# A change to a kernel

A Trainium2 kernel in Tile. Each change is traced through the code before it is run; then its result is given, and at the end why.

## The inputs

From the reference program:

~~~python
kernel_name = 'mk_pixart_resid_d2_seqx_r8_7837e1'
~~~

The reference program's inputs, by name, type and shape:

~~~text
x: float32 [16, 128, 128]
cond_1024: float32 [16, 128]
ctx_1024: float32 [16, 77, 128]
L0_xcond_attn1_wq: float32 [128, 1024]
L0_xcond_attn1_wk: float32 [128, 1024]
L0_xcond_attn1_wv: float32 [128, 1024]
L0_xcond_attn1_wo: float32 [1024, 128]
L0_xcond_attn1_bo: float32 [128]
L0_xcond_attn2_wq: float32 [128, 1024]
L0_xcond_attn2_wk: float32 [128, 1024]
L0_xcond_attn2_wv: float32 [128, 1024]
L0_xcond_attn2_wo: float32 [1024, 128]
L0_xcond_attn2_bo: float32 [128]
L0_xcond_ff_w1: float32 [128, 1024]
L0_xcond_ff_b1: float32 [1024]
L0_xcond_ff_w2: float32 [512, 128]
L0_xcond_ff_b2: float32 [128]
L0_xcond_norm1_w: float32 [128, 256]
L0_xcond_norm1_b: float32 [256]
L0_xcond_norm2_w: float32 [128, 256]
L0_xcond_norm2_b: float32 [256]
L0_xcond_norm3_w: float32 [128, 256]
L0_xcond_norm3_b: float32 [256]
L0_ffn_sg: float32 [352, 128]
L0_ffn_su: float32 [352, 128]
L0_ffn_sd: float32 [128, 352]
L0_ffn_rg: float32 [7, 352, 128]
L0_ffn_ru: float32 [7, 352, 128]
L0_ffn_rd: float32 [7, 128, 352]
L0_ffn_wr: float32 [7, 128]
L0_ffn_rb: float32 [7]
L1_xcond_q_mu: float32 [1, 1, 128]
L1_xcond_q_logsig: float32 [1, 1, 128]
L1_xcond_lnkv_g: float32 [128]
L1_xcond_lnkv_b: float32 [128]
L1_xcond_lnq_g: float32 [128]
L1_xcond_lnq_b: float32 [128]
L1_xcond_lnm_g: float32 [128]
L1_xcond_lnm_b: float32 [128]
L1_xcond_lnp_g: float32 [128]
L1_xcond_lnp_b: float32 [128]
L1_xcond_wk: float32 [128, 128]
L1_xcond_bk: float32 [128]
L1_xcond_wv: float32 [128, 128]
L1_xcond_bv: float32 [128]
L1_xcond_wq: float32 [128, 128]
L1_xcond_bq: float32 [128]
L1_xcond_wu: float32 [128, 128]
L1_xcond_bu: float32 [128]
L1_xcond_w1: float32 [128, 128]
L1_xcond_b1: float32 [128]
L1_xcond_w2: float32 [128, 128]
L1_xcond_b2: float32 [128]
L1_ffn_w_gate: float32 [128, 8]
L1_ffn_b_gate: float32 [8]
L1_ffn_W1: float32 [8, 128, 512]
L1_ffn_b1: float32 [8, 512]
L1_ffn_W2: float32 [8, 512, 128]
L1_ffn_b2: float32 [8, 128]
~~~

## The kernel

This version passes the check below. Parts that the changes do not touch are left out, as marked.

~~~python
import math
from contextlib import ExitStack
import concourse.bass as bass
import concourse.tile as tile
from concourse import mybir
from concourse._compat import with_exitstack
from concourse.ap import dram_disjoint_views
from concourse.masks import make_identity
F32 = mybir.dt.float32
I32 = mybir.dt.int32
AF = mybir.ActivationFunctionType
ALU = mybir.AluOpType
AX = mybir.AxisListType
PSUM = bass.MemoryType.PSUM
P = 128
B = 16
D = 128
NC = 77
H = 16
DH = 64
EX0 = 8
I0 = 352
EX1 = 8
M1 = 512
# ... lines 25 to 31 stand in the diff
    return (pairs + ne * (P - 1)) // P
C_NORM = 0
C_FFB1 = 6
C_LNKV, C_LNQ, C_LNM = 14, 16, 18
C_BK, C_BV, C_BQ, C_B1S = 20, 21, 22, 23
N_COLS = 24
(R_BO1, R_BO2, R_FFB2, R_QMU, R_QLS, R_LNPG, R_LNPB, R_BU, R_B2S) = range(9)
R_COND = 9
# ... lines 40 to 42 left out
def pixart_kernel(
    ctx: ExitStack,
# ... lines 45 to 50 left out
    rows: bass.AP,
    norm_w: bass.AP,
    attn_w: bass.AP,
    glu_w: bass.AP,
    moe0_w: bass.AP,
    slot_w: bass.AP,
    moe1_w: bass.AP,
    gate_w: bass.AP,
    out: bass.AP,
):
    nc = tc.nc
    V, S, G, PE = nc.vector, nc.scalar, nc.gpsimd, nc.tensor
    const = ctx.enter_context(tc.tile_pool(name="const", bufs=1))
# ... lines 64 to 107 stand in the diff
    def scratch(nm, nt):
        z = dram.tile([nt * P, D], F32, name=f"sorted_z{nm}")
        y = dram.tile([nt * P, D], F32, name=f"sorted_y{nm}")
        for j in range(0, nt, 4):
            n = min(4, nt - j)
            dma(out=z[j * P : (j + n) * P, :].rearrange("(k p) d -> p k d", p=P), in_=zero_sb[:, :n, :])
        return z, y
    ident = const.tile([P, P], F32, name="ident")
    make_identity(nc, ident)
    def col(i, p=P):
        return cols_sb[:p, i : i + 1]
# ... lines 119 to 125 stand in the diff
        V.tensor_scalar(ada_sh[:, k, :], pe[:, 1, :], col(C_NORM + 2 * k + 1), None, ALU.add)
    mhalf = const.tile([P, 4], F32, name="mhalf")
    G.memset(mhalf, -0.5)
    def small(nm, tag, p, n, lane):
        return sm.tile([P, 4], F32, name=f"{tag}{nm}", tag=f"{tag}{lane}", bufs=6 if lane == "" else 2)[:p, :n]
    def rsqrt(v, p, n, nm, lane):
        y = small(nm, "y", p, n, lane)
        G.tensor_tensor(y, v, mhalf[:p, :n], ALU.pow)
        return y
    def ln_stats(src, p, n, nm, lane=""):
        st = sm.tile([P, 4, 6], F32, name=f"st{nm}", tag=f"st{lane}", bufs=6 if lane == "" else 2)[:p, :n, :]
        for i in range(n):
            V.bn_stats(st[:, i, :], src[:, i, :])
        me, qe, mo, qo = (st[:, :, k] for k in (1, 2, 4, 5))
        dm, mean, q = (small(nm, k, p, n, lane) for k in ("dm", "mv", "qq"))
        V.tensor_tensor(dm, me, mo, ALU.subtract)
        V.scalar_tensor_tensor(q, qe, D * LN_EPS, qo, ALU.add, ALU.add)
        V.scalar_tensor_tensor(dm, dm, 0.25, dm, ALU.mult, ALU.mult)
        V.scalar_tensor_tensor(q, q, 1.0 / D, dm, ALU.mult, ALU.add)
        rs = rsqrt(q, p, n, nm, lane)
        V.tensor_tensor(mean, me, mo, ALU.add)
        V.tensor_scalar(mean, mean, 0.5, None, ALU.mult)
        return rs, mean
    def normalize(dst, src, rs, mean, n):
        for i in range(n):
# ... lines 151 to 158 stand in the diff
        normalize(dst, src, rs, mean, k)
        for i in range(k, n):
# ... lines 161 to 168 stand in the diff
    def row_add(ap, k, n):
# ... lines 170 to 277 stand in the diff
            V.tensor_scalar(
# ... lines 279 to 287 stand in the diff
            for c in range(n):
                PE.matmul(
# ... lines 290 to 339 stand in the diff
                ps[j] = wide(f"glu{g}_{c}_{j}")
# ... lines 341 to 349 stand in the diff
        m = small(nm, "m", P, 4, lane)
        V.tensor_reduce(m, lg, AX.X, ALU.max)
        V.tensor_tensor(oh, lg, m.unsqueeze(2).to_broadcast([P, 4, ne]), ALU.is_equal)
        desc = srow[:, 23 - ne : 23].unsqueeze(1).to_broadcast([P, 4, ne])
        V.tensor_tensor(oh, oh, desc, ALU.mult)
        f = small(nm, "f", P, 4, lane)
        V.tensor_reduce(f, oh, AX.X, ALU.max)
# ... lines 357 to 368 stand in the diff
        out=before, in_=before, compare_op=ALU.is_gt, fill=0.0, base=0, pattern=[[1, P]], channel_multiplier=-1
    )
    ones = rt.tile([P, P], F32, name="ones")
    G.memset(ones, 1.0)
    NTM = n_tiles(2 * PARTS[0][1] * P, EX0 - 1)
    tile0 = rt.tile([P, NTM], F32, name="tile0")
    G.iota(tile0, pattern=[[P, NTM]], base=0, channel_multiplier=0, allow_small_or_imprecise_dtypes=True)
    w_issue = []
    class Routed:
        def __init__(self, kind, part, ne, nk, w, w0):
            self.nm = nm = f"{kind}{part}_"
            self.part, self.ne, self.nk, self.w, self.w0 = part, ne, nk, w, w0
            self.b0, self.nb = PARTS[part]
# ... lines 382 to 388 stand in the diff
            self.wk = self.tile([P, nk, nb], "wk")
            V.memset(self.any[:, nb, :], 0.0)
            V.memset(self.cum[:, 0, :], 0.0)
        def tile(self, shape, tag, dt=F32):
            return rt.tile(shape, dt, name=f"{tag}{self.nm}", tag=f"{tag}{self.part}")
        def group(self, i):
            return slice(4 * i, 4 * i + 4)
        def normed(self, i, nm):
            g = self.b0 // 4 + i
            rg = r[:, 4 * g : 4 * g + 4, :]
# ... lines 399 to 405 stand in the diff
        def count(self, i):
            for b in range(4 * i, 4 * i + 4):
# ... lines 408 to 414 stand in the diff
            V.tensor_scalar(ci, pr[:, nb, :], float(P - 1), None, ALU.add)
            V.tensor_scalar(ci, ci, 7, 7, ALU.logical_shift_right, ALU.logical_shift_left)
            sc = [rt.tile([P, 16], F32, name=f"sc{nm}{k}", tag=f"sc{k}") for k in range(4)]
            for t in sc:
                V.memset(t[:, :8], 0.0)
            V.tensor_copy(sc[0][:, 8 : 8 + ne], ci)
            for k in range(3):
                V.tensor_tensor(
                    sc[k + 1][:, 8 : 8 + ne], sc[k][:, 8 : 8 + ne], sc[k][:, 8 - (1 << k) : 8 + ne - (1 << k)], ALU.add
                )
            ends, starts = sc[3][:, 8 : 8 + ne], sc[3][:, 7 : 7 + ne]
            past = rt.tile([P, NTM, 8], F32, name=f"past{nm}", tag="past")[:1, :nt, :ne]
            V.tensor_tensor(
                past, tile0[:1, :nt].unsqueeze(2).to_broadcast([1, nt, ne]),
                ends[:1].unsqueeze(1).to_broadcast([1, nt, ne]), ALU.is_ge,
            )
            te = rt.tile([1, NTM], F32, name=f"te{nm}", tag="te")[:, :nt]
# ... lines 432 to 435 left out
            at = rt.tile([P, nb, ne], F32, name=f"at{nm}", tag="at")
# ... lines 437 to 440 left out
            self.slot = self.tile([P, nk * nb], "slot", I32)
            V.tensor_copy(self.slot, sl.rearrange("p k b -> p (k b)"))
            self.ws = []
        def weights(self):
# ... lines 445 to 448 left out
            with tc.issue_after(w_issue[-1]) if w_issue else ExitStack():
# ... lines 450 to 452 left out
                w_issue.append(dma(out=w[:, : self.w.shape[1]], in_=self.w[bass.ds(row, P), :]).ins)
            self.ws.append(w)
        def scatter(self):
            for _ in range(WBUFS - 1):
                self.weights()
            nb = self.nb
            views = dram_disjoint_views(self.sz, self.nk * nb)
            for n in range(self.nk * nb):
                G.indirect_dma_start(
                    out=views[n], out_offset=bass.IndirectOffsetOnAxis(ap=self.slot[:, n : n + 1], axis=0),
                    in_=self.z[:, n % nb, :], in_offset=None,
                )
        def tiles(self, up, down):
            nt, zs, zT, acts = self.nt, {}, {}, {}
# ... lines 467 to 473 stand in the diff
                    )
                PE.transpose(t, zs[0][:, j % 4, :], ident)
                zT[j] = ph.tile([P, P], F32, name=f"zTn{self.nm}{j}", tag="zTn", bufs=3)
                S.copy(zT[j], t)
            def finish(j):
                y = psX.tile([P, D], F32, name=f"yn{self.nm}{j}", tag="x")
                ys = ph.tile([P, D], F32, name=f"ys{self.nm}{j}", tag="ysn", bufs=4)
                down(self.ws[j], acts[j], y, ys)
                self.weights()
                nc.scalar.dma_start(out=self.sy[j * P : (j + 1) * P, :], in_=ys)
            turn(0, psX.tile([P, P], F32, name=f"tn{self.nm}", tag="x"))
# ... lines 485 to 494 left out
        def combine(self, i):
            for b in range(4 * i, 4 * i + 4):
                for k in range(self.nk):
                    yb = ph.tile([P, D], F32, name=f"yg{self.nm}{b}_{k}", tag="ygn", bufs=4)
                    n = k * self.nb + b
                    G.indirect_dma_start(
                        out=yb, out_offset=None, in_=self.sy,
                        in_offset=bass.IndirectOffsetOnAxis(ap=self.slot[:, n : n + 1], axis=0),
                    )
                    rb = r[:, self.b0 + b, :]
                    V.scalar_tensor_tensor(rb, yb, self.wk[:, k, b : b + 1], rb, ALU.mult, ALU.add)
    def moe0_route(R, i):
        nm, gs, g = f"{R.nm}{i}", R.group(i), R.b0 // 4 + i
        zT = R.normed(i, nm)
        ne = EX0 - 1
        lg = router(g, zT, 0, ne, 0, nm)
        m1 = one_hot_max(lg, ne, f"a{nm}", R.oh[:, 0, gs, :], g)
# ... lines 512 to 518 left out
        V.tensor_tensor(th, m1, m2, ALU.subtract)
        S.activation(th, th, AF.Tanh, scale=0.5)
        V.tensor_scalar(R.wk[:, 0, gs], th, 0.5, 0.5, ALU.mult, ALU.add)
        V.tensor_scalar(R.wk[:, 1, gs], th, -0.5, 0.5, ALU.mult, ALU.add)
        return zT
    def silu_gate(a, gate, up, nm, n):
        th = ph.tile([P, 512], F32, name=f"th{nm}", tag="gate")[:, :n]
        S.activation(th, gate, AF.Tanh, scale=0.5)
        gs = ph.tile([P, 512], F32, name=f"gs{nm}", tag="gate2")[:, :n]
        V.scalar_tensor_tensor(gs, th, 1.0, gate, ALU.add, ALU.mult)
# ... lines 529 to 543 stand in the diff
        ps = []
        for j in range(2):
            ps.append(wide(f"gu{nm}_{j}"))
            for c in range(3):
                k = j * IP + c * P
# ... lines 549 to 555 stand in the diff
        for c in range(3):
            PE.matmul(
                y, lhsT=a[:, c * P : (c + 1) * P], rhs=w[:, 2 * IP + c * D : 2 * IP + (c + 1) * D],
                start=(c == 0), stop=(c == 2),
            )
        S.copy(ys, y)
# ... lines 562 to 588 stand in the diff
            vu[:, b0 : b0 + 4, 0:D], pu[:NC], brow[:NC, R_BU, :].unsqueeze(1).to_broadcast([NC, 4, D]), ALU.add
# ... lines 590 to 598 stand in the diff
        rs, mean = ln_stats(rg, P, 4, f"n{g}", g)
        normalize(sl, rg, rs, mean, 4)
        V.tensor_tensor(sl, sl, eqs.unsqueeze(1).to_broadcast([P, 4, D]), ALU.mult)
# ... lines 602 to 628 stand in the diff
                pl[:, i, :], lhsT=skT[:, b * NC : (b + 1) * NC], rhs=qT[:, i * P : (i + 1) * P], start=True, stop=True
            )
        mx = small(nm, "smx", NC, 4, g)
        V.tensor_reduce(mx, pl, AX.X, ALU.max)
        e = work(g, f"se{nm}", [P, 4, P])[:NC]
        V.tensor_tensor(e, pl, mx.unsqueeze(2).to_broadcast([NC, 4, P]), ALU.subtract)
        S.activation(e, e, AF.Exp, scale=SC)
        ri = small(nm, "sri", NC, 4, g)
        V.tensor_reduce(ri, e, AX.X, ALU.add)
        V.reciprocal(ri, ri)
        for i in range(4):
            G.tensor_scalar(e[:, i, :], e[:, i, :], ri[:, i : i + 1], 1e-8, ALU.mult, ALU.add)
        return e
# ... lines 642 to 648 stand in the diff
            ri = small(f"{nm}_{h}", "sru", P, 2, g)
            V.reciprocal(ri, pu[:, :, D])
            for i in range(2):
                sl = slots[:, b0 + 2 * h + i, :]
                V.scalar_tensor_tensor(sl, pu[:, i, 0:D], ri[:, i : i + 1], sl, ALU.mult, ALU.add)
    def slot_mlp_in(it, g):
        return slot_norm_t(g, f"m{it}_{g}", C_LNM)
# ... lines 656 to 672 stand in the diff
        rs, mean = ln_stats(sl, P, 4, f"p{it}_{g}", g)
        normalize_on(sl, sl, rs, mean, 4, 0, f"p{it}_{g}", g)
        for k, op in ((R_LNPG, ALU.mult), (R_LNPB, ALU.add)):
            V.tensor_tensor(sl, sl, brow[:, k, :].unsqueeze(1).to_broadcast([P, 4, D]), op)
    def moe1_route(R, i):
        nm, gs, g = f"{R.nm}{i}", R.group(i), R.b0 // 4 + i
        zT = R.normed(i, nm)
        lg = router(g, zT, 7, EX1, 7, nm)
        m = one_hot_max(lg, EX1, nm, R.oh[:, 0, gs, :], g)
        V.tensor_copy(R.any[:, gs, :], R.oh[:, 0, gs, :])
        R.count(i)
        ex = sm.tile([P, 4, 8], F32, name=f"ex{nm}", tag=f"lg2{g}", bufs=1)
        V.tensor_tensor(ex, lg, m.unsqueeze(2).to_broadcast([P, 4, EX1]), ALU.subtract)
        S.activation(ex, ex, AF.Exp)
        pm = R.wk[:, 0, gs]
        V.tensor_reduce(pm, ex, AX.X, ALU.add)
        V.reciprocal(pm, pm)
    def moe1_up(w, zT, nm):
        acts = []
        for j in range(2):
            ps = wide(f"h1{nm}_{j}")
            spare = ps[:, 3 * P :]
# ... lines 695 to 701 stand in the diff
                    S.activation(a[:, c, :], src, AF.Relu, bias=w[:, b1 : b1 + 1])
                else:
                    V.tensor_scalar(a[:, c, :], src, w[:, b1 : b1 + 1], 0.0, ALU.add, ALU.max)
                acts.append(a[:, c, :])
            if j == 0:
                yield spare
        yield acts
    def moe1_down(w, a, y, ys):
# ... lines 710 to 716 stand in the diff
        gs = range(b0 // 4, (b0 + nb) // 4)
        for g in gs:
            slot_init(g)
        for it in range(T_SLOTS):
            qs = {g: slot_query(it, g) for g in gs}
            es = {g: slot_attend(it, g, qs[g]) for g in gs}
            hs = {}
            for g in gs:
                slot_update(it, g, es[g])
                hs[g] = slot_mlp_in(it, g)
            for g in gs:
                slot_mlp(it, g, hs[g])
            for g in gs:
                slot_close(it, g)
# ... lines 731 to 740 stand in the diff
        R.scatter()
        return z
# ... lines 743 to 765 stand in the diff
    for p in range(2):
        for i in range(PARTS[p][1] // 4):
            m1[p].combine(i)
            b0 = PARTS[p][0] + 4 * i
            dma(out=outr[:, b0 : b0 + 4, :], in_=r[:, b0 : b0 + 4, :])
def _layout(a):
    import numpy as np
    cat = np.concatenate
    def chunks(w):
        return cat(np.split(w, w.shape[0] // P, axis=0), axis=1)
# ... lines 776 to 782 left out
    rows = cat(
# ... lines 784 to 800 left out
        for w1, w2, b1, b2 in zip(*[a["L1_ffn_" + n] for n in ("W1", "W2", "b1", "b2")])
# ... lines 802 to 817 left out
def kernel(**inputs):
# ... lines 819 to 825 left out
    for name, v in _layout({k: _np.asarray(v) for k, v in inputs.items()}).items():
        v = _np.ascontiguousarray(v)
        arrays[f"in_{name}_dram"] = v
        args.append(nc.dram_tensor(f"in_{name}_dram", v.shape, _mybir.dt.from_np(v.dtype), kind="ExternalInput").ap())
    args.append(nc.dram_tensor("out_0_dram", (B, P, D), _mybir.dt.float32, kind="ExternalOutput").ap())
# ... lines 831 to 834 left out
~~~

## The check

Each version is built for the chip and then run in the instruction-level simulator with its race detector on. The run must end, and the outputs must be finite and agree with the reference within bounds. A version can fail by a data race, a semaphore race, a deadlock, NaN or inf, wrong values, a read of memory that it has not written, or a refusal by the build. The simulator fills memory that was never written with NaN and refuses most reads of bytes that still belong to an earlier tile. Tile gives a tile its slot at its first write; tiles of one tag take their slots in the order in which the code first writes them, while other ready work may be reordered; a deadlock over slots is found when the kernel is built.

## Change 1, to the kernel above

~~~diff
--- before.py
+++ after.py
@@ -25,7 +25,7 @@
 T_SLOTS = 3
 LN_EPS = 1e-5
 PARTS = ((0, 12), (12, 4))
-WBUFS = 6
+WBUFS = 4
 WT = 1156
 IP = 384
 def n_tiles(pairs, ne):
@@ -64,44 +64,59 @@
     sm = ctx.enter_context(tc.tile_pool(name="sm", bufs=6))
     zp = ctx.enter_context(tc.tile_pool(name="zp", bufs=2))
     att_ctx = ExitStack()
-    psS = att_ctx.enter_context(tc.tile_pool(name="psS", bufs=2, space=PSUM))
-    psT = att_ctx.enter_context(tc.tile_pool(name="psT", bufs=2, space=PSUM))
-    psM = att_ctx.enter_context(tc.tile_pool(name="psM", bufs=2, space=PSUM))
-    x0 = const.tile([P, B, D], F32, name="x0")
     r = const.tile([P, B, D], F32, name="r")
     cols_sb = const.tile([P, N_COLS], F32, name="cols_sb")
     condT = const.tile([P, B], F32, name="condT")
-    attc = att_ctx.enter_context(tc.tile_pool(name="attc", bufs=1))
-    normw = attc.tile([P, 6, D], F32, name="normw")
-    ctxT = attc.tile([P, B * NC], F32, name="ctxT")
     brow = const.tile([P, 9, D], F32, name="brow")
     srow = const.tile([P, 23], F32, name="srow")
     gluw = const.tile([P, 12, D], F32, name="gluw")
     slotw = const.tile([P, 6, D], F32, name="slotw")
     gatew = const.tile([P, 15], F32, name="gatew")
     wsh = const.tile([P, 3 * IP], F32, name="wsh")
+    ccond = const.tile([B, D], F32, name="ccond")
     xr = x.rearrange("b s d -> s b d")
     dma = nc.sync.dma_start
-    wpool = att_ctx.enter_context(tc.tile_pool(name="w", bufs=4))
-    def load_w(src, n, name):
-        t = wpool.tile([P, n], F32, name=name, tag="w")
-        dma(out=t, in_=src)
-        return t
-    dma(out=x0[:, 0:2, :], in_=xr[:, 0:2, :])
+    class Attention:
+        def __init__(self, part, es, ring):
+            self.part, self.ring = part, ring
+            self.b0, self.nb = PARTS[part]
+            self.sb = es.enter_context(tc.tile_pool(name=f"att{part}", bufs=ring, reuse_waits="tile"))
+            px, tag = (self.sb, "x0") if part == 0 else (zp, "x")
+            self.x = px.tile([P, self.nb, D], F32, name=f"x{part}", tag=tag, bufs=part + 1)
+            self.ctxT = self.sb.tile([P, self.nb * NC], F32, name=f"ctxT{part}", bufs=1)
+            self.w = []
+        def load_x(self, b, n):
+            b0 = self.b0 + b
+            dma(out=self.x[:, b : b + n, :], in_=xr[:, b0 : b0 + n, :])
+        def load_ctx(self):
+            dma(out=self.ctxT, in_=ctx_feat[:, self.b0 * NC : (self.b0 + self.nb) * NC])
+        def load_w(self, k):
+            t = self.sb.tile([P, 2048], F32, name=f"wa{self.part}_{k}", tag=f"w{k % 2}")
+            dma(out=t, in_=attn_w[k])
+            self.w.append(t)
+    att = Attention(0, att_ctx, 2)
+    normw = att.sb.tile([P, 6, D], F32, name="normw", bufs=1)
+    att.load_x(0, 2)
     dma(out=cols_sb, in_=cols)
     dma(out=condT, in_=cond_t)
     dma(out=normw, in_=norm_w.rearrange("p (k d) -> p k d", d=D))
-    w_att = [load_w(attn_w[0], 2048, "wa0"), load_w(attn_w[1], 2048, "wa1")]
+    att.load_w(0)
+    att.load_w(1)
     dma(out=brow, in_=rows[0, 0 : 9 * D].partition_broadcast(P).rearrange("p (k d) -> p k d", d=D))
     dma(out=srow, in_=rows[0, R_SMALL * D : N_ROWS].partition_broadcast(P))
-    for b in range(2, B, 2):
-        dma(out=x0[:, b : b + 2, :], in_=xr[:, b : b + 2, :])
-    dma(out=ctxT, in_=ctx_feat)
-    w_att += [load_w(attn_w[2], 2048, "wa2"), load_w(attn_w[3], 2048, "wa3")]
+    for b in range(2, PARTS[0][1], 2):
+        att.load_x(b, 2)
+    att.load_ctx()
+    att.load_w(2)
+    att.load_w(3)
     dma(out=gluw, in_=glu_w.rearrange("p (k d) -> p k d", d=D))
     dma(out=gatew, in_=gate_w)
     dma(out=wsh, in_=moe0_w[0:P, :])
     dma(out=slotw, in_=slot_w.rearrange("p (k d) -> p k d", d=D))
+    dma(out=ccond, in_=rows[0, R_COND * D : (R_COND + B) * D].rearrange("(b d) -> b d", d=D))
+    att.psS = att_ctx.enter_context(tc.tile_pool(name="psS", bufs=2, space=PSUM))
+    att.psT = att_ctx.enter_context(tc.tile_pool(name="psT", bufs=2, space=PSUM))
+    att.psM = att_ctx.enter_context(tc.tile_pool(name="psM", bufs=2, space=PSUM))
     dram = ctx.enter_context(tc.tile_pool(name="dram", bufs=1, space=bass.MemoryType.DRAM))
     zero_sb = zp.tile([P, 4, D], F32, name="zero_sb", tag="z")
     G.memset(zero_sb, 0.0)
@@ -119,7 +134,7 @@
     ada_sc = const.tile([P, 3, B], F32, name="ada_sc")
     ada_sh = const.tile([P, 3, B], F32, name="ada_sh")
     for k in range(3):
-        pe = psM.tile([P, 2, B], F32, name=f"ada{k}", tag="mm")
+        pe = att.psM.tile([P, 2, B], F32, name=f"ada{k}", tag="mm")
         for j in range(2):
             PE.matmul(pe[:, j, :], lhsT=normw[:, 2 * k + j, :], rhs=condT, start=True, stop=True)
         V.tensor_scalar(ada_sc[:, k, :], pe[:, 0, :], col(C_NORM + 2 * k), 1.0, ALU.add, ALU.add)
@@ -151,8 +166,6 @@
             V.tensor_scalar(
                 dst[:, i, :], src[:, i, :], mean[:, i : i + 1], rs[:, i : i + 1], ALU.subtract, ALU.mult
             )
-    def t_tag(g):
-        return "t"
     def normalize_on(dst, src, rs, mean, n, k, nm, lane):
         nmr = small(nm, "nmr", P, n - k, lane)
         V.scalar_tensor_tensor(nmr, mean[:, k:n], -1.0, rs[:, k:n], ALU.mult, ALU.mult)
@@ -161,8 +174,7 @@
             S.activation(
                 dst[:, i, :], src[:, i, :], AF.Identity, bias=nmr[:, i - k : i - k + 1], scale=rs[:, i : i + 1]
             )
-    def transpose_n(z, p, n, nm, g=0):
-        t = psT.tile([P, 4, P], F32, name=f"t{nm}", tag=t_tag(g))
+    def transpose_n(z, p, n, t):
         for i in range(n):
             PE.transpose(t[:, i, :p], z[:, i, :], ident[:p, :p])
         return t
@@ -170,108 +182,154 @@
         G.tensor_tensor(ap, ap, brow[:, k, :].unsqueeze(1).to_broadcast([P, n, D]), ALU.add)
     GB = 2
     GT = GB * P
-    def attn_prologue(g, ap_):
-        ph, gi = divmod(g, B // GB)
-        b0 = gi * GB
+    def attn_query_key(A, ph, gi):
+        b0 = A.b0 + gi * GB
+        nm = f"{A.part}_{ph}_{gi}"
         rg = r[:, b0 : b0 + GB, :]
-        z = zp.tile([P, 4, D], F32, name=f"za{g}", tag="z")
+        z = zp.tile([P, 4, D], F32, name=f"za{nm}", tag="z")[:, :GB, :]
         if ph == 0:
-            xg = x0[:, b0 : b0 + GB, :]
-            rs, mean = ln_stats(xg, P, GB, f"i{g}")
+            xg = A.x[:, gi * GB : gi * GB + GB, :]
+            rs, mean = ln_stats(xg, P, GB, f"i{nm}", A.lane)
             normalize(rg, xg, rs, mean, GB)
-        rs, mean = ln_stats(rg, P, GB, f"j{g}")
+        rs, mean = ln_stats(rg, P, GB, f"j{nm}", A.lane)
         normalize(z, rg, rs, mean, GB)
         row_add(rg, R_BO1 if ph == 0 else R_BO2, GB)
-        t = transpose_n(z, P, GB, f"a{g}")
-        hT = zp.tile([P, 512], F32, name=f"ha{g}", tag="h")
+        t = transpose_n(z, P, GB, A.bank("t", [P, 4, P], f"ta{nm}"))
+        hT = zp.tile([P, 512], F32, name=f"ha{nm}", tag="h")[:, :GT]
         for i in range(GB):
             b = b0 + i
             S.activation(
                 hT[:, i * P : (i + 1) * P], t[:, i, :], AF.Identity,
                 bias=ada_sh[:, ph, b : b + 1], scale=ada_sc[:, ph, b : b + 1],
             )
-        hT = hT[:, :GT]
         nk = P if ph == 0 else NC
-        kvT = hT if ph == 0 else ctxT[:, b0 * NC : (b0 + GB) * NC]
-        wqk, wvo = w_att[2 * ph], w_att[2 * ph + 1]
-        qT = ap_.tile([P, 8, GT], F32, name=f"q{g}", tag="q")
-        kT = ap_.tile([P, 8, GT], F32, name=f"k{g}", tag="k")
-        v = ap_.tile([P, GB, H, DH], F32, name=f"v{g}", tag="v")
+        kvT = hT if ph == 0 else A.ctxT[:, gi * GB * NC : (gi + 1) * GB * NC]
+        wqk, wvo = A.w[2 * ph], A.w[2 * ph + 1]
+        qT = A.sb.tile([P, 8, GT], F32, name=f"q{nm}", tag="q")
+        kT = A.sb.tile([P, 8, GT], F32, name=f"k{nm}", tag="k")
         for dst, src, w0, n in ((qT, hT, 0, GT), (kT, kvT, 1024, GB * nk)):
             for c in range(0, 8, 2):
-                pq = psM.tile([P, 2, 256], F32, name=f"pq{g}_{w0}_{c}", tag="mm")
+                pq = A.bank("mm", [P, 2, 256], f"pq{nm}_{w0}_{c}")
                 for j in range(2):
                     w = w0 + (c + j) * P
                     PE.matmul(pq[:, j, :n], lhsT=wqk[:, w : w + P], rhs=src, start=True, stop=True)
                 S.copy(dst[:, c : c + 2, :n], pq[:, :, :n])
-        for i in range(GB):
-            for hh in range(2):
-                pv = psM.tile([P, 8, DH], F32, name=f"pv{g}_{i}_{hh}", tag="mm")
-                PE.matmul(
-                    pv[:nk].rearrange("p h d -> p (h d)"), lhsT=kvT[:, i * nk : (i + 1) * nk],
-                    rhs=wvo[:, hh * 512 : (hh + 1) * 512], start=True, stop=True,
-                )
-                S.copy(v[:nk, i, hh * 8 : (hh + 1) * 8, :], pv[:nk])
-        return dict(ph=ph, b0=b0, nk=nk, qT=qT, kT=kT, v=v, wo=wvo, g=g)
-    def scores(st, i, hg, ap_):
-        nk, nm = st["nk"], f"{st['g']}_{i}_{hg}"
-        ps = psS.tile([P, 2, 512], F32, name=f"s{nm}", tag="s")
+        return dict(b0=b0, nk=nk, qT=qT, kT=kT, kvT=kvT, w=wvo, nm=nm)
+    def attn_value(A, st, i):
+        nk, nm = st["nk"], f"{st['nm']}_{i}"
+        st["v", i] = v = A.sb.tile([P, H, DH], F32, name=f"v{nm}", tag="v", bufs=A.vbufs)
+        for hh in range(2):
+            pv = A.bank("mm", [P, 8, DH], f"pv{nm}_{hh}")
+            PE.matmul(
+                pv[:nk].rearrange("p h d -> p (h d)"), lhsT=st["kvT"][:, i * nk : (i + 1) * nk],
+                rhs=st["w"][:, hh * 512 : (hh + 1) * 512], start=True, stop=True,
+            )
+            S.copy(v[:nk, hh * 8 : (hh + 1) * 8, :], pv[:nk])
+    def scores(A, st, i, hg):
+        nk, nm = st["nk"], f"{st['nm']}_{i}_{hg}"
+        pairs = A.scores(nm)
         for j in range(4):
             for par in range(2):
                 h0, c = par * DH, 4 * hg + j
                 PE.matmul(
-                    ps[:, par, j * nk : (j + 1) * nk],
+                    pairs[par // (2 // len(pairs))][:, par % (2 // len(pairs)), j * nk : (j + 1) * nk],
                     lhsT=st["qT"][h0 : h0 + DH, c, i * P : (i + 1) * P],
                     rhs=st["kT"][h0 : h0 + DH, c, i * nk : (i + 1) * nk],
                     start=True, stop=True,
                 )
-        pv = ps[:, :, : 4 * nk].rearrange("p a (j k) -> p a j k", k=nk)
-        mx = sm.tile([P, 2, 4], F32, name=f"mx{nm}", tag="mx")
-        V.tensor_reduce(mx, pv, AX.X, ALU.max)
-        e = ap_.tile([P, 2, 4, P], F32, name=f"e{nm}", tag="e", bufs=4)[:, :, :, :nk]
-        V.tensor_tensor(e, pv, mx.unsqueeze(3).to_broadcast([P, 2, 4, nk]), ALU.subtract)
-        S.activation(e, e, AF.Exp, scale=1.0 / math.sqrt(DH))
-        ri = sm.tile([P, 2, 4], F32, name=f"ri{nm}", tag="ri")
-        V.tensor_reduce(ri, e, AX.X, ALU.add)
-        V.reciprocal(ri, ri)
-        G.tensor_tensor(e, e, ri.unsqueeze(3).to_broadcast([P, 2, 4, nk]), ALU.mult)
-        return e
-    def attend_t(st, i, hg, e, ap_):
-        nk, nm = st["nk"], f"{st['g']}_{i}_{hg}"
-        eT = ap_.tile([P, 2, 4, P], F32, name=f"eT{nm}", tag="eT", bufs=3)
+        n = 2 // len(pairs)
+        out = []
+        for k, ps in enumerate(pairs):
+            pv = ps[:, :, : 4 * nk].rearrange("p a (j k) -> p a j k", k=nk)
+            mx = sm.tile([P, 2, 4], F32, name=f"mx{nm}_{k}", tag=f"mx{A.lane}")[:, :n]
+            V.tensor_reduce(mx, pv, AX.X, ALU.max)
+            e = A.sb.tile([P, n, 4, P], F32, name=f"e{nm}_{k}", tag="e", bufs=A.ebufs)[:, :, :, :nk]
+            V.tensor_tensor(e, pv, mx.unsqueeze(3).to_broadcast([P, n, 4, nk]), ALU.subtract)
+            S.activation(e, e, AF.Exp, scale=1.0 / math.sqrt(DH))
+            ri = sm.tile([P, 2, 4], F32, name=f"ri{nm}_{k}", tag=f"ri{A.lane}")[:, :n]
+            V.tensor_reduce(ri, e, AX.X, ALU.add)
+            V.reciprocal(ri, ri)
+            G.tensor_tensor(e, e, ri.unsqueeze(3).to_broadcast([P, n, 4, nk]), ALU.mult)
+            out += [e[:, a] for a in range(n)]
+        return out
+    def attend_t(A, st, i, hg, e):
+        nk, nm = st["nk"], f"{st['nm']}_{i}_{hg}"
+        out = []
         for par in range(2):
-            t = psT.tile([P, 4, P], F32, name=f"te{nm}_{par}", tag="t")
+            t = A.bank("t", [P, 4, P], f"te{nm}_{par}")
             for j in range(4):
-                PE.transpose(t[:nk, j, :], e[:, par, j, :], ident)
-            (S.copy if par == 0 else V.tensor_copy)(eT[:nk, par], t[:nk])
-        return eT
-    def attend_v(st, i, hg, eT, oT):
-        nk, nm = st["nk"], f"{st['g']}_{i}_{hg}"
-        po = psM.tile([P, 4, P], F32, name=f"po{nm}", tag="mm")
+                PE.transpose(t[:nk, j, :], e[par][:, j, :], ident)
+            eT = A.sb.tile([P, 4, P], F32, name=f"eT{nm}_{par}", tag="eT", bufs=4)
+            (S.copy if par == 0 else V.tensor_copy)(eT[:nk], t[:nk])
+            out.append(eT)
+        return out
+    def attend_v(A, st, i, hg, eT, oT):
+        nk = st["nk"]
+        po = A.bank("mm", [P, 4, P], f"po{st['nm']}_{i}_{hg}")
         for j in range(4):
             for par in range(2):
                 PE.matmul(
-                    po[par * DH : (par + 1) * DH, j, :], lhsT=st["v"][:nk, i, 8 * hg + 2 * j + par, :],
-                    rhs=eT[:nk, par, j, :], start=True, stop=True,
+                    po[par * DH : (par + 1) * DH, j, :], lhsT=st["v", i][:nk, 8 * hg + 2 * j + par, :],
+                    rhs=eT[par][:nk, j, :], start=True, stop=True,
                 )
         (S.copy if hg == 0 else V.tensor_copy)(oT[:, 4 * hg : 4 * hg + 4, :], po)
-    def attn_project(st, i, oT):
+    def attn_project(A, st, i, oT):
         b = st["b0"] + i
-        y = psM.tile([P, D], F32, name=f"ya{st['g']}_{i}", tag="mm")
+        y = A.bank("mm", [P, D], f"ya{st['nm']}_{i}")
         for c in range(8):
             PE.matmul(
-                y, lhsT=oT[:, c, :], rhs=st["wo"][:, 1024 + c * D : 1024 + (c + 1) * D],
+                y, lhsT=oT[:, c, :], rhs=st["w"][:, 1024 + c * D : 1024 + (c + 1) * D],
                 start=(c == 0), stop=(c == 7),
             )
         V.tensor_tensor(r[:, b, :], y, r[:, b, :], ALU.add)
-    def norm_t(g, nm):
+    def attentions(A):
+        groups = [(ph, gi) for ph in range(2) for gi in range(A.nb // GB)]
+        units = [(n, i) for n in range(len(groups)) for i in range(GB)]
+        states = {}
+        def prepare(n):
+            if n < len(groups):
+                while len(A.w) < 2 * groups[n][0] + 2:
+                    A.load_w(len(A.w))
+                states[n] = attn_query_key(A, *groups[n])
+                if A.ring == 2:
+                    for i in range(GB):
+                        attn_value(A, states[n], i)
+        prepare(0)
+        e_next = [scores(A, states[0], 0, hg) for hg in range(2)]
+        late = None
+        for n, (g, i) in enumerate(units):
+            st, e, e_next = states[g], e_next, []
+            if i == 2 - A.ring:
+                prepare(g + 1)
+            nxt = units[n + 1] if n + 1 < len(units) else None
+            oT = A.sb.tile([P, 8, P], F32, name=f"oT{A.part}_{g}_{i}", tag="oT")
+            if A.ring == 2:
+                if nxt:
+                    e_next = [scores(A, states[nxt[0]], nxt[1], hg) for hg in range(2)]
+                eT = [attend_t(A, st, i, hg, e[hg]) for hg in range(2)]
+                if late:
+                    attn_project(A, *late)
+                for hg in range(2):
+                    attend_v(A, st, i, hg, eT[hg], oT)
+            else:
+                attn_value(A, st, i)
+                for hg in range(2):
+                    if nxt:
+                        e_next.append(scores(A, states[nxt[0]], nxt[1], hg))
+                    eT = attend_t(A, st, i, hg, e[hg])
+                    if late and hg == 0:
+                        attn_project(A, *late)
+                    attend_v(A, st, i, hg, eT, oT)
+            late = (st, i, oT)
+        attn_project(A, *late)
+    def glu_prologue(g):
         rg = r[:, 4 * g : 4 * g + 4, :]
-        rs, mean = ln_stats(rg, P, 4, nm)
-        z = zp.tile([P, 4, D], F32, name=f"z{nm}", tag="z")
+        rs, mean = ln_stats(rg, P, 4, f"gl{g}", g)
+        z = zp.tile([P, 4, D], F32, name=f"zgl{g}", tag="z")
         normalize(z, rg, rs, mean, 4)
-        return transpose_n(z, P, 4, nm, g)
-    def glu_prologue(g):
-        t = norm_t(g, f"gl{g}")
+        xg = zp.tile([P, 4, D], F32, name=f"xg{g}", tag="x")
+        dma(out=xg, in_=xr[:, 4 * g : 4 * g + 4, :])
+        t = transpose_n(z, P, 4, lane(g, [P, 4, P], f"tgl{g}"))
         hT = zp.tile([P, 512], F32, name=f"hg{g}", tag="h")
         for i in range(4):
             b = 4 * g + i
@@ -279,9 +337,8 @@
                 hT[:, i * P : (i + 1) * P], t[:, i, :], ada_sc[:, 2, b : b + 1], ada_sh[:, 2, b : b + 1],
                 ALU.mult, ALU.add,
             )
-        rg = r[:, 4 * g : 4 * g + 4, :]
         row_add(rg, R_FFB2, 4)
-        G.tensor_tensor(rg, rg, x0[:, 4 * g : 4 * g + 4, :], ALU.add)
+        G.tensor_tensor(rg, rg, xg, ALU.add)
         return hT
     def token_major(y, lhs, rhs, n):
         for t in range(4):
@@ -290,50 +347,24 @@
                     y[:, t, :], lhsT=lhs(c)[:, t * P : (t + 1) * P], rhs=rhs(c),
                     start=(c == 0), stop=(c == n - 1),
                 )
-    NG = 2 * B // GB
-    ap_ = att_ctx.enter_context(tc.tile_pool(name="att", bufs=2))
-    if True:
-        units = [(g, i) for g in range(NG) for i in range(GB)]
-        states = {0: attn_prologue(0, ap_)}
-        e_next = [scores(states[0], 0, hg, ap_) for hg in range(2)]
-        late = None
-        glu_h = {}
-        for n, (g, i) in enumerate(units):
-            if i == 0:
-                if g + 1 < NG:
-                    states[g + 1] = attn_prologue(g + 1, ap_)
-                else:
-                    glu_h[0] = glu_prologue(0)
-            e = e_next
-            if n + 1 < len(units):
-                g1, i1 = units[n + 1]
-                e_next = [scores(states[g1], i1, hg, ap_) for hg in range(2)]
-            oT = ap_.tile([P, 8, P], F32, name=f"oT{g}_{i}", tag="oT")
-            eT = [attend_t(states[g], i, hg, e[hg], ap_) for hg in range(2)]
-            if late:
-                attn_project(*late)
-            for hg in range(2):
-                attend_v(states[g], i, hg, eT[hg], oT)
-            late = (states[g], i, oT)
-        attn_project(*late)
+    att.lane, att.ebufs, att.vbufs = "", 4, 4
+    att.bank = lambda tag, shape, nm: (att.psT if tag == "t" else att.psM).tile(shape, F32, name=nm, tag=tag)
+    att.scores = lambda nm: [att.psS.tile([P, 2, 512], F32, name=f"s{nm}", tag="s")]
+    attentions(att)
     att_ctx.close()
-    psS = ctx.enter_context(tc.tile_pool(name="psS2", bufs=3, space=PSUM))
-    psX = ctx.enter_context(tc.tile_pool(name="psX", bufs=1, space=PSUM))
-    psT = psM = ctx.enter_context(tc.tile_pool(name="psL", bufs=1, space=PSUM))
-    def t_tag(g):
-        return f"mm{g}"
+    psS = ctx.enter_context(tc.tile_pool(name="psS2", bufs=2, space=PSUM, reuse_waits="tile"))
+    psX = ctx.enter_context(tc.tile_pool(name="psX", bufs=1, space=PSUM, reuse_waits="tile"))
+    psL = ctx.enter_context(tc.tile_pool(name="psL", bufs=1, space=PSUM, reuse_waits="tile"))
+    def lane(g, shape, nm):
+        return psL.tile(shape, F32, name=nm, tag=f"mm{g}", bufs=1 if g < 3 else 2)
     def wide(nm):
         return psS.tile([P, 512], F32, name=nm, tag="s")
-    ph = ctx.enter_context(tc.tile_pool(name="ph", bufs=2))
-    wt = ctx.enter_context(tc.tile_pool(name="wt", bufs=WBUFS))
-    rt = ctx.enter_context(tc.tile_pool(name="rt", bufs=1))
-    slp = ctx.enter_context(tc.tile_pool(name="slp", bufs=1))
-    ctxn = slp.tile([NC, B, D], F32, name="ctxn")
-    dma(out=ctxn, in_=ctx_tok.rearrange("b n d -> n b d"))
-    cb = slp.tile([1, B, D], F32, name="cb")
-    dma(out=cb, in_=rows[0:1, R_COND * D : (R_COND + B) * D].rearrange("p (b d) -> p b d", d=D))
+    ph = ctx.enter_context(tc.tile_pool(name="ph", bufs=2, reuse_waits="tile"))
+    wt = ctx.enter_context(tc.tile_pool(name="wt", bufs=WBUFS, reuse_waits="tile"))
+    rt = ctx.enter_context(tc.tile_pool(name="rt", bufs=1, reuse_waits="tile"))
+    slp = ctx.enter_context(tc.tile_pool(name="slp", bufs=1, reuse_waits="tile"))
     def glu_body(g, hT):
-        u = ph.tile([P, 4, 512], F32, name=f"u{g}", tag="act")
+        u = [ph.tile([P, 512], F32, name=f"u{g}_{c}", tag="act", bufs=5) for c in range(4)]
         for c in range(4):
             ps = {}
             for j in (1, 0):
@@ -341,9 +372,9 @@
                 PE.matmul(ps[j], lhsT=gluw[:, 4 * j + c, :], rhs=hT, start=True, stop=True)
             ge = ph.tile([P, 512], F32, name=f"ge{g}_{c}", tag="gate")
             S.activation(ge, ps[1], AF.Gelu, bias=col(C_FFB1 + 4 + c))
-            V.scalar_tensor_tensor(u[:, c, :], ps[0], col(C_FFB1 + c), ge, ALU.add, ALU.mult)
+            V.scalar_tensor_tensor(u[c], ps[0], col(C_FFB1 + c), ge, ALU.add, ALU.mult)
         y = psX.tile([P, 4, D], F32, name=f"yg{g}", tag="x")
-        token_major(y, lambda c: u[:, c, :], lambda c: gluw[:, 8 + c, :], 4)
+        token_major(y, lambda c: u[c], lambda c: gluw[:, 8 + c, :], 4)
         rg = r[:, 4 * g : 4 * g + 4, :]
         V.tensor_tensor(rg, y, rg, ALU.add)
     def one_hot_max(lg, ne, nm, oh, lane):
@@ -357,12 +388,13 @@
         V.tensor_tensor(oh, oh, f.unsqueeze(2).to_broadcast([P, 4, ne]), ALU.is_equal)
         return m
     def router(i, zT, w0, ne, bias0, nm):
-        pl = psM.tile([P, 4, 8], F32, name=f"pl{nm}", tag=t_tag(i))
+        pl = lane(i, [P, 4, 8], f"pl{nm}")
         for t in range(4):
             PE.matmul(pl[:, t, :ne], lhsT=zT[:, t * P : (t + 1) * P], rhs=gatew[:, w0 : w0 + ne], start=True, stop=True)
         lg = sm.tile([P, 4, 8], F32, name=f"lg{nm}", tag=f"lg{i}", bufs=1)[:, :, :ne]
         V.tensor_tensor(lg, pl[:, :, :ne], srow[:, bias0 : bias0 + ne].unsqueeze(1).to_broadcast([P, 4, ne]), ALU.add)
         return lg
+    slots = slp.tile([P, B, D], F32, name="slots")
     before = rt.tile([P, P], F32, name="before")
     G.memset(before, 1.0)
     G.affine_select(
@@ -382,7 +414,7 @@
             nb = self.nb
             self.nt = n_tiles(nk * nb * P, ne)
             self.sz, self.sy = scratch(nm, self.nt)
-            self.z = self.tile([P, nb, D], "z")
+            self.z = slots[:, self.b0 : self.b0 + nb, :]
             self.oh = self.tile([P, nk, nb, ne], "oh")
             self.any = self.tile([P, nb + 1, ne], "any")
             self.cum = self.tile([P, nb + 1, ne], "cum")
@@ -399,7 +431,7 @@
             rs, mean = ln_stats(rg, P, 4, nm, g)
             z = self.z[:, self.group(i), :]
             normalize(z, rg, rs, mean, 4)
-            t = transpose_n(z, P, 4, nm, g)
+            t = transpose_n(z, P, 4, lane(g, [P, 4, P], f"t{nm}"))
             zT = rt.tile([P, 512], F32, name=f"zT{nm}", tag="zT", bufs=3)
             S.copy(zT, t.rearrange("p a b -> p (a b)"))
             return zT
@@ -408,7 +440,7 @@
                 V.tensor_tensor(self.cum[:, b + 1, :], self.cum[:, b, :], self.any[:, b, :], ALU.add)
         def sort(self):
             nm, ne, nk, nt, nb = self.nm, self.ne, self.nk, self.nt, self.nb
-            pr = psM.tile([P, nb + 1, ne], F32, name=f"rank{nm}", tag=t_tag(self.b0 // 4))
+            pr = lane(self.b0 // 4, [P, nb + 1, ne], f"rank{nm}")
             PE.matmul(pr, lhsT=before, rhs=self.any, start=True, stop=False)
             PE.matmul(pr, lhsT=ones, rhs=self.cum, start=False, stop=True)
             ci = rt.tile([P, ne], I32, name=f"ci{nm}", tag="ci")
@@ -467,7 +499,7 @@
             def turn(j, t):
                 if j % 4 == 0:
                     n = min(4, nt - j)
-                    zs[0] = rt.tile([P, 4, D], F32, name=f"zs{self.nm}{j}", tag="zs", bufs=3)
+                    zs[0] = rt.tile([P, 4, D], F32, name=f"zs{self.nm}{j}", tag="zs", bufs=2)
                     dma(
                         out=zs[0][:, :n, :],
                         in_=self.sz[j * P : (j + n) * P, :].rearrange("(k p) d -> p k d", p=P),
@@ -529,15 +561,15 @@
         V.scalar_tensor_tensor(a, gs, 0.5, up, ALU.mult, ALU.mult)
     def moe0_shared(R, i, zT):
         g = R.b0 // 4 + i
-        a = ph.tile([P, 3, 512], F32, name=f"ma{g}", tag="act")
+        a = [ph.tile([P, 512], F32, name=f"ma{g}_{c}", tag="act", bufs=5) for c in range(3)]
         for c in range(3):
             ps = [wide(f"gu{g}_{c}_{j}") for j in range(2)]
             for j in range(2):
                 w = j * IP + c * P
                 PE.matmul(ps[j], lhsT=wsh[:, w : w + P], rhs=zT, start=True, stop=True)
-            silu_gate(a[:, c, :], ps[0], ps[1], f"s{g}_{c}", 512)
+            silu_gate(a[c], ps[0], ps[1], f"s{g}_{c}", 512)
         y = psX.tile([P, 4, D], F32, name=f"ym{g}", tag="x")
-        token_major(y, lambda c: a[:, c, :], lambda c: wsh[:, 2 * IP + c * D : 2 * IP + (c + 1) * D], 3)
+        token_major(y, lambda c: a[c], lambda c: wsh[:, 2 * IP + c * D : 2 * IP + (c + 1) * D], 3)
         rg = r[:, 4 * g : 4 * g + 4, :]
         V.tensor_tensor(rg, y, rg, ALU.add)
     def moe0_up(w, zT, nm):
@@ -549,7 +581,7 @@
                 PE.matmul(ps[j][:, c * P : (c + 1) * P], lhsT=w[:, k : k + P], rhs=zT, start=True, stop=True)
             if j == 0:
                 yield ps[0][:, IP:]
-        a = ph.tile([P, IP], F32, name=f"a{nm}", tag="acts", bufs=3)
+        a = ph.tile([P, IP], F32, name=f"a{nm}", tag="acts", bufs=4)
         silu_gate(a, ps[0][:, :IP], ps[1][:, :IP], nm, IP)
         yield a
     def moe0_down(w, a, y, ys):
@@ -562,27 +594,27 @@
     W_K, W_V, W_Q, W_U, W_1, W_2 = range(6)
     skT = slp.tile([P, B * NC], F32, name="skT")
     vu = slp.tile([NC, B, D + 1], F32, name="vu")
-    slots = slp.tile([P, B, D], F32, name="slots")
     eqs = slp.tile([P, D], F32, name="eqs")
     def slot_context(g):
         b0, n = 4 * g, 4 * NC
-        cg = ctxn[:, b0 : b0 + 4, :]
+        cg = slp.tile([NC, 4, D], F32, name=f"ctx{g}", tag="ctx")
+        dma(out=cg, in_=ctx_tok.rearrange("b n d -> n b d")[:, b0 : b0 + 4, :])
         rs, mean = ln_stats(cg, NC, 4, f"c{g}", g)
         z = zp.tile([P, 4, D], F32, name=f"zc{g}", tag="z")[:NC]
         normalize(z, cg, rs, mean, 4)
-        t = transpose_n(z, NC, 4, f"c{g}", g)
+        t = transpose_n(z, NC, 4, lane(g, [P, 4, P], f"tc{g}"))
         xT = zp.tile([P, 512], F32, name=f"hc{g}", tag="h")[:, :n]
         V.tensor_scalar(
             xT.rearrange("p (b n) -> p b n", n=NC), t[:, :, :NC], col(C_LNKV), col(C_LNKV + 1), ALU.mult, ALU.add
         )
-        pk = psM.tile([P, 512], F32, name=f"pk{g}", tag=t_tag(g))
+        pk = lane(g, [P, 512], f"pk{g}")
         PE.matmul(pk[:, :n], lhsT=slotw[:, W_K, :], rhs=xT, start=True, stop=True)
         V.tensor_scalar(skT[:, b0 * NC : b0 * NC + n], pk[:, :n], col(C_BK), None, ALU.add)
-        pv = psM.tile([P, 512], F32, name=f"pvs{g}", tag=t_tag(g))
+        pv = lane(g, [P, 512], f"pvs{g}")
         PE.matmul(pv[:, :n], lhsT=slotw[:, W_V, :], rhs=xT, start=True, stop=True)
         vT = ph.tile([P, 512], F32, name=f"vT{g}", tag="gate")[:, :n]
         V.tensor_scalar(vT, pv[:, :n], col(C_BV), None, ALU.add)
-        pu = psM.tile([P, 4, D], F32, name=f"pu{g}", tag=t_tag(g))
+        pu = lane(g, [P, 4, D], f"pu{g}")
         for i in range(4):
             PE.matmul(pu[:NC, i, :], lhsT=vT[:, i * NC : (i + 1) * NC], rhs=slotw[:, W_U, :], start=True, stop=True)
         V.tensor_tensor(
@@ -590,9 +622,9 @@
         )
     def slot_prologue():
         G.memset(vu[:, :, D : D + 1], 1.0)
-        G.tensor_tensor(cb, cb, brow[:1, R_B2S, :].unsqueeze(1).to_broadcast([1, B, D]), ALU.add)
+        G.tensor_tensor(ccond, ccond, brow[:B, R_B2S, :], ALU.add)
         S.activation(eqs, brow[:, R_QLS, :], AF.Exp)
-        for g in range(4):
+        for g in range(3):
             slot_context(g)
     def slot_init(g):
         sl, rg = slots[:, 4 * g : 4 * g + 4, :], r[:, 4 * g : 4 * g + 4, :]
@@ -602,27 +634,27 @@
         row_add(sl, R_QMU, 4)
     SC = math.sqrt(D)
     def work(g, nm, shape=(P, 512)):
-        return spool.tile(list(shape), F32, name=nm, tag=f"w{g}")
+        return spools[g // 3].tile(list(shape), F32, name=nm, tag=f"w{g}")
     def slot_norm_t(g, nm, c):
         sl = slots[:, 4 * g : 4 * g + 4, :]
         rs, mean = ln_stats(sl, P, 4, nm, g)
         z = work(g, f"z{nm}", [P, 4, D])
         normalize_on(z, sl, rs, mean, 4, 2, nm, g)
-        t = transpose_n(z, P, 4, nm, g)
+        t = transpose_n(z, P, 4, lane(g, [P, 4, P], f"t{nm}"))
         hT = work(g, f"h{nm}")
         S.activation(hT, t.rearrange("p a b -> p (a b)"), AF.Identity, bias=col(c + 1), scale=col(c))
         return hT
     def slot_query(it, g):
         nm = f"q{it}_{g}"
         hT = slot_norm_t(g, nm, C_LNQ)
-        pq = psM.tile([P, 512], F32, name=f"p{nm}", tag=t_tag(g))
+        pq = lane(g, [P, 512], f"p{nm}")
         PE.matmul(pq, lhsT=slotw[:, W_Q, :], rhs=hT, start=True, stop=True)
         qT = work(g, f"qs{nm}")
         S.activation(qT, pq, AF.Identity, bias=col(C_BQ))
         return qT
     def slot_attend(it, g, qT):
         nm, b0 = f"{it}_{g}", 4 * g
-        pl = psM.tile([P, 4, P], F32, name=f"pls{nm}", tag=t_tag(g))[:NC]
+        pl = lane(g, [P, 4, P], f"pls{nm}")[:NC]
         for i in range(4):
             b = b0 + i
             PE.matmul(
@@ -642,7 +674,7 @@
     def slot_update(it, g, e):
         nm, b0 = f"{it}_{g}", 4 * g
         for h in range(2):
-            pu = psM.tile([P, 2, D + 1], F32, name=f"su{nm}_{h}", tag=t_tag(g))
+            pu = lane(g, [P, 2, D + 1], f"su{nm}_{h}")
             for i in range(2):
                 k = 2 * h + i
                 PE.matmul(pu[:, i, :], lhsT=e[:, k, :], rhs=vu[:, b0 + k, :], start=True, stop=True)
@@ -656,17 +688,15 @@
     def slot_mlp(it, g, hT):
         nm = f"{it}_{g}"
         sl = slots[:, 4 * g : 4 * g + 4, :]
-        p1 = psM.tile([P, 512], F32, name=f"p1{nm}", tag=t_tag(g))
+        p1 = lane(g, [P, 512], f"p1{nm}")
         PE.matmul(p1, lhsT=slotw[:, W_1, :], rhs=hT, start=True, stop=True)
         ge = work(g, f"sge{nm}")
         S.activation(ge, p1, AF.Gelu, bias=col(C_B1S))
-        y = psM.tile([P, 4, D], F32, name=f"ys{nm}", tag=t_tag(g))
-        PE.matmul(
-            y.rearrange("p a d -> p (a d)"), lhsT=ones[:1, :],
-            rhs=cb[:, 4 * g : 4 * g + 4, :].rearrange("p a d -> p (a d)"), start=True, stop=False,
-        )
+        y = lane(g, [P, 4, D], f"ys{nm}")
         for t in range(4):
-            PE.matmul(y[:, t, :], lhsT=ge[:, t * P : (t + 1) * P], rhs=slotw[:, W_2, :], start=False, stop=(t == 3))
+            b = 4 * g + t
+            PE.matmul(y[:, t, :], lhsT=ident[:B, b : b + 1].to_broadcast([B, P]), rhs=ccond, start=True, stop=False)
+            PE.matmul(y[:, t, :], lhsT=ge[:, t * P : (t + 1) * P], rhs=slotw[:, W_2, :], start=False, stop=True)
         V.tensor_tensor(sl, y, sl, ALU.add)
     def slot_close(it, g):
         sl = slots[:, 4 * g : 4 * g + 4, :]
@@ -695,7 +725,7 @@
             for c in range(2):
                 k = (2 * j + c) * P
                 PE.matmul(ps[:, c * P : (c + 1) * P], lhsT=w[:, k : k + P], rhs=zT, start=True, stop=True)
-            a = ph.tile([P, 2, P], F32, name=f"a{nm}_{j}", tag=f"acts{j}", bufs=3)
+            a = ph.tile([P, 2, P], F32, name=f"a{nm}_{j}", tag="acts", bufs=4)
             for c in range(2):
                 src, b1 = ps[:, c * P : (c + 1) * P], 2 * M1 + 2 * j + c
                 if j == 0:
@@ -710,7 +740,7 @@
         for c in range(4):
             PE.matmul(y, lhsT=a[c], rhs=w[:, M1 + c * D : M1 + (c + 1) * D], start=(c == 0), stop=(c == 3))
         V.tensor_tensor(ys, y, w[:, 2 * M1 + 4 : 2 * M1 + 4 + D], ALU.add)
-    spool = ctx.enter_context(tc.tile_pool(name="sp", bufs=2))
+    spools = {0: ctx.enter_context(tc.tile_pool(name="sp", bufs=2, reuse_waits="tile"))}
     outr = out.rearrange("b s d -> s b d")
     def slot_turns(part):
         b0, nb = PARTS[part]
@@ -731,10 +761,6 @@
         for g in gs:
             rg = r[:, 4 * g : 4 * g + 4, :]
             V.tensor_tensor(rg, rg, slots[:, 4 * g : 4 * g + 4, :], ALU.add)
-    def glu(g):
-        if g < 3:
-            glu_h[g + 1] = glu_prologue(g + 1)
-        glu_body(g, glu_h[g])
     def sort(R, route):
         z = [route(R, i) for i in range(R.nb // 4)]
         R.sort()
@@ -743,23 +769,38 @@
     def combine(R):
         for i in range(R.nb // 4):
             R.combine(i)
-    m0 = [Routed("m", p, EX0 - 1, 2, moe0_w, P) for p in range(2)]
+    def routed(kind, ne, nk, w, w0):
+        return [Routed(kind, p, ne, nk, w, w0) for p in range(2)]
+    m0 = routed("m", EX0 - 1, 2, moe0_w, P)
+    glu_h = {0: glu_prologue(0)}
     for g in range(3):
-        glu(g)
+        if g < 2:
+            glu_h[g + 1] = glu_prologue(g + 1)
+        glu_body(g, glu_h[g])
     zT0 = sort(m0[0], moe0_route)
-    glu(3)
+    slot_prologue()
     for i in range(3):
         moe0_shared(m0[0], i, zT0[i])
     m0[0].tiles(moe0_up, moe0_down)
+    combine(m0[0])
+    slot_turns(0)
+    with ExitStack() as es:
+        att = Attention(1, es, 1)
+        att.lane, att.ebufs, att.vbufs = "b", 6, 1
+        att.bank = lambda tag, shape, nm: lane(3, shape, nm)
+        att.scores = lambda nm: [lane(3, [P, 1, 512], f"s{nm}_{par}") for par in range(2)]
+        att.load_x(0, 4)
+        att.load_ctx()
+        attentions(att)
+    spools[1] = ctx.enter_context(tc.tile_pool(name="sp3", bufs=2, reuse_waits="tile"))
+    glu_body(3, glu_prologue(3))
     zT0 = sort(m0[1], moe0_route)
-    slot_prologue()
-    combine(m0[0])
+    slot_context(3)
     moe0_shared(m0[1], 0, zT0[0])
     m0[1].tiles(moe0_up, moe0_down)
     combine(m0[1])
-    slot_turns(0)
     slot_turns(1)
-    m1 = [Routed("n", p, EX1, 1, moe1_w, 0) for p in range(2)]
+    m1 = routed("n", EX1, 1, moe1_w, 0)
     for p in range(2):
         sort(m1[p], moe1_route)
         m1[p].tiles(moe1_up, moe1_down)
~~~

### Trace

1. The diff, hunk by hunk.
   - `WBUFS` goes from 6 to 4.
   - `x0` and `ctxT` move into a new class `Attention`. Its pool has `bufs=ring`, its weight tiles carry tag `w{k % 2}`, and `ccond` is added.
   - The ada matmuls use `att.psM`. `t_tag` is removed and `transpose_n` takes the bank as an argument.
   - The attention body is split into `attn_query_key`, `attn_value`, `scores`, `attend_t`, `attend_v`, `attn_project` and the driver `attentions`, with tags q, k, v, e, eT, oT.
   - `glu_prologue` reloads x through zp tag `x`.
   - PSUM pools after attention: `psS2` 2, `psX` 1, `psL` tags mm0..mm2 one each and mm3 two.
   - GLU and shared activations become lists under tag `act`, bufs 5.
   - Routed `z` becomes a view of `slots`. `zs` gets bufs 2, and `acts` is one tag with bufs 4.
   - Slot context is loaded per group (tag `ctx`). `cb` becomes a matmul on `ccond`. `spools` has two pools.
   - The schedule changes: part 1 attention runs after `slot_turns(0)` as `Attention(1, es, 1)`, on lane 3.

2. PSUM totals. The first phase has `psS` with 2 tiles of [2,512] fp32, which is 4 banks, plus 2 and 2, giving 8. The later phase has 2 + 1 + (1+1+1+2) = 8. The Trainium skill gives 8 banks of 2 KiB per partition, so both fit exactly. A [P,1,512] score tile is one bank.

3. SBUF at the fullest point, with part 1 attention open, in bytes per partition.
   - const: 8192+96+64+4608+92+6144+3072+60+4608+512+512+384+16 = 28360.
   - zp: three tags of 2 x 2048 = 12288.
   - ph: 10240+8192+6144+1536+2048+2048 = 30208.
   - wt: 4 x 4624 = 18496.
   - slp: 8192+4928+8256+512+2048 = 23936.
   - sp: 12288.
   - att1: 1232+16384+16384+4096+12288+8192+4096 = 62672.
   - These sum to 188248. The usable space is about 208 KiB, which leaves about 24,600 for `sm` and `rt`. `rt` is about 16000 and `sm` about 7200 from the printed shapes, with some lines left out. That appears to fit narrowly, though the total is not exact.

4. Part 0, `ring=2`. Tags w0 and w1 have two slots each, so wa0_0..wa0_3 all stay resident. `prepare(g+1)` runs at `i == 2 - A.ring`, which is i=0. q and k have 2 slots, for groups g and g+1. v has 4 slots and each group writes 2. e has 4 slots of [2,4,128]: two for the current unit and two for the next. This closes.

5. Slot MLP: `lhsT=ident[:B, b : b + 1].to_broadcast([B, P])`, `rhs=ccond`. K is 16 and M is 128, so out[m, d] = ccond[b, d]. `ccond` is loaded by DMA and gets R_B2S added on `brow[:B]`, in `slot_prologue`, before use. Each t has its own `start=True` and then accumulates at once. A later start clears bits over the bank but not data, and the earlier t is already complete, so the values hold.

6. Do `slots` and `z` clash? `m0[0].z` covers slots 0..11. It is read by the scatter, which is traced before `slot_init` rewrites it. `m1` routes only after `rg` has taken the slots. Each of these is an access to the same tile, so Tile orders them. This closes.

7. Part 1, `Attention(1, es, 1)`: the pool has `bufs=1`. `load_w` gives no `bufs`, so tag w0 has one slot and tag w1 has one slot. nb=4, GB=2, so groups = [(0,0), (0,1), (1,0), (1,1)] and there are eight units, (0,0) to (3,1). `prepare(g+1)` runs at `i == 1`.
   - Before the loop, `prepare(0)` loads wa1_0 (slot w0) and wa1_1 (slot w1).
   - n=0, unit (0,0): `attn_value`, then scores of (0,1), transposes, `attend_v`.
   - n=1, unit (0,1): `prepare(1)` needs len(A.w) ≥ 2 and loads nothing. q and k of group 0 were last read by the scores of (0,1), issued at n=0, so their single slots can turn over. hT of groups 0 and 1 fill the two `h` slots.

8. e has 6 slots of one par each. Four are live at the start of an iteration and scores hg 0 takes two more. `attend_t` hg 0 frees two before scores hg 1 takes them. v has one slot, and `attend_v` of the preceding unit is traced before the next `attn_value`. Both close.

9. The phase crossing, n=3, unit (1,1): `prepare(2)` meets `while len(A.w) < 2 * groups[n][0] + 2` with bound 4.
   - wa1_2 goes to slot w0. Its old tile wa1_0 was last read by the q/k matmuls of group 1, already traced at n=1, so this is free.
   - wa1_3 goes to slot w1. Its old tile wa1_1 is `st["w"]` of group 1, still to be read by `attn_value(A, st, 1)` at n=3 and by the projection of (1,1).
   - Can the DMA simply wait? Group 2's q/k use only wa1_2, and n=3's remaining work uses wa1_1, so n=3 completes. At its end `late = (st1, 1, oT)`.

10. n=4, unit (2,0), traced order:
   - `attn_value(A, st, 0)` allocates `pv = A.bank("mm", ...)`, a tile of tag mm3, and its first write is a matmul with `rhs=st["w"][:, hh * 512 : ...]`, where st["w"] is wa1_3.
   - Then come scores of (2,1), mm3 tiles, and `attend_t` hg 0, mm3 tiles.
   - Then `attn_project(A, *late)`: `y = A.bank("mm", ...)`, also mm3, with `rhs=st["w"][:, 1024 + c * D : ...]`, where st["w"] is wa1_1.
   
   `att.bank` ignores its tag argument and always returns `lane(3, shape, nm)`, so both are tiles of one tag, and `pv` is first written before `y`.

11. Can reordering save it? The dependencies are:
   - the DMA into wa1_3 needs slot w1, which is released only after every reader of wa1_1, including the projection of (1,1);
   - that projection writes `y` of mm3, whose slot is taken after the earlier mm3 tiles, `pv` of (2,0) included;
   - the first write of that `pv` needs the data of wa1_3.
   
   The second mm3 slot does not help, because tiles of one tag take slots at their first writes in code order and `y` cannot pass `pv`. Other ready work cannot break the cycle either, since none of it releases wa1_1.

12. Part 0 avoids this: its w tags have two slots. The cycle needs the single weight slot together with the late projection.

13. Remaining places. `acts` bufs 4 for moe1 takes two tiles per routed tile, enough for two tiles in flight; the driving loop (485 to 494) is left out, so the depth is not decided here. Likewise `WBUFS - 1` = 3 preloads. `spools[g // 3]` yields key 0 for g 0..2 and key 1 for g=3, which exists before `slot_turns(1)`. zp `x` holds x1 and the xg tiles in two slots, each consumed before reuse.

14. Weighing: the cycle of steps 9 to 11 depends on no timing and is met while slots are assigned, before any simulation. The narrow SBUF sum of step 3 is the only earlier possible stop, and it appears to fit. The forecast is a deadlock over the w1 slot of the part 1 attention, found at the build.

Verdict before the run: it deadlocks (chance of passing: 6 in 100).

### Result

The version deadlocked.

~~~text
DeadlockException: Deadlock detected!
Tile anyn1__9232 (needed by I-9235, InstMemset from kernel.py::422) is waiting for a slot of tag 'any1' of pool 'rt' (bufs=1); all of that tag's slots are held by anym1__3444.
Tile cumn1__9233 (needed by I-9236, InstMemset from kernel.py::423) is waiting for a slot of tag 'cum1' of pool 'rt' (bufs=1); all of that tag's slots are held by cumm1__3445.
Tile wa1_3_7278 (needed by I-7279, InstDMACopy from kernel.py::95) is waiting for a slot of tag 'w1' of pool 'att1' (bufs=1); all of that tag's slots are held by wa1_1_6714.
Tile scn0_0_9396 (needed by I-9400, InstMemset from kernel.py::451) is waiting for a slot of tag 'sc0' of pool 'rt' (bufs=1); all of that tag's slots are held by scm1_0_8115.
Tile scn0_1_9397 (needed by I-9401, InstMemset from kernel.py::451) is waiting for a slot of tag 'sc1' of pool 'rt' (bufs=1); all of that tag's slots are held by scm1_1_8116.
Tile scn0_2_9398 (needed by I-9402, InstMemset from kernel.py::451) is waiting for a slot of tag 'sc2' of pool 'rt' (bufs=1); all of that tag's slots are held by scm1_2_8117.
Tile scn0_3_9399 (needed by I-9403, InstMemset from kernel.py::451) is waiting for a slot of tag 'sc3' of pool 'rt' (bufs=1); all of that tag's slots are held by scm1_3_8118.
If the tiles on a line above must be live at the same time, raise bufs= for their tag or give some of them another tag.
  line 872, in kernel: with _tile.TileContext(nc) as tc:
~~~

## Trying a fix

Steps 9 to 11 found this fault: `wa1_3_7278` waits for the only 'w1' slot of 'att1', held by `wa1_1_6714`. A repair must issue the late projection before `pv`, because a second slot costs 8192 bytes against step 3's narrow margin.

~~~diff
--- before.py
+++ after.py
@@ -313,4 +313,6 @@
                     attend_v(A, st, i, hg, eT[hg], oT)
             else:
+                if late:
+                    attn_project(A, *late)
                 attn_value(A, st, i)
                 for hg in range(2):
@@ -318,6 +320,4 @@
                         e_next.append(scores(A, states[nxt[0]], nxt[1], hg))
                     eT = attend_t(A, st, i, hg, e[hg])
-                    if late and hg == 0:
-                        attn_project(A, *late)
                     attend_v(A, st, i, hg, eT, oT)
             late = (st, i, oT)
~~~

At n=4 the projection of (1,1) now takes its mm3 slot before `pv` and needs only `oT`, `wa1_1` and `r`, all supplied by n=3. It then frees w1 for `wa1_3`. Tile counts and sizes stay the same. The risks are a later deadlock hidden by this one, such as `acts` with four slots behind the left-out tile loop, or the narrow SBUF total. Neither is seen in the printed lines, so a pass is more likely. Chance of passing: 82 in 100.

The patched version passed the check.

The run confirms that the moved projection ends the deadlock and that no hidden fault or space limit stops this version; it was not run on a chip. The patch cures the fault for the check. It moves the projection at each part 1 unit that has one waiting, although only n=4 needs it, and gives up its place behind the next scores and hg 0's transposes. "A repair must issue the late projection before `pv`" is too strong: a second w1 slot was not tried, and the margin rests partly on left-out lines.

## Why change 1 failed

The rule that decides the case is the stated one on slots: tiles of one tag are first written in code order, so a reader whose output tile comes later in a tag cannot pass an earlier tile that waits for its data. Before the change, the pool `w` had `bufs=4` for its single tag, so all four attention weights stayed resident and a late projection never stood before a reload.

On a chip. The build stops while the instructions are being ordered, so no program exists and nothing reaches a chip.

The trace in hindsight. Steps 9 to 11 decided it and hold. No second fault showed. In step 3 the listed parts do sum to 188248 bytes, leaving about 24,600; its figures for `rt` and `sm` were estimates resting partly on left-out lines. The patched version changes no pool, so its pass settles that the space suffices. Step 13 left the moe1 depth open because the driving loop is left out; the same pass closes that doubt.

To carry over. When a weight tag is cut to one slot and work is deferred across a reload, check that the old tile's last reader takes its PSUM slot before any tile of the same PSUM tag whose first write needs the new weights.
